# A change to a kernel

A Trainium2 kernel in Tile. Each change is traced through the code before it is run; then its result is given, and at the end why.

## The inputs

The reference program's inputs, by name, type and shape:

~~~text
x: float32 [64, 64, 128]
ctx_1024: float32 [64, 64, 128]
mask_BxSx1_ff1: float32 [64, 64, 1]
mask_BxSx1024_bf0: bool [64, 64, 128]
mask_Bx1xSxS2_if1: int32 [64, 1, 64, 64]
mask_Bx1xSxS2_ik0: int32 [64, 1, 64, 64]
L0_xattn_content_bias: float32 [16, 64]
L0_xattn_position_bias: float32 [16, 64]
L0_xattn_Wq: float32 [128, 1024]
L0_xattn_Wk: float32 [128, 1024]
L0_xattn_Wv: float32 [128, 1024]
L0_xattn_Wr: float32 [128, 1024]
L0_xattn_Wo: float32 [1024, 128]
L0_xattn_ln1_g: float32 [128]
L0_xattn_ln1_b: float32 [128]
L0_xattn_W1: float32 [128, 512]
L0_xattn_b1: float32 [512]
L0_xattn_W2: float32 [512, 128]
L0_xattn_b2: float32 [128]
L0_xattn_ln2_g: float32 [128]
L0_xattn_ln2_b: float32 [128]
L1_xattn_msa_Wv: float32 [8, 8]
L1_xattn_msa_Wk: float32 [8, 8]
L1_xattn_msa_Wq: float32 [8, 8]
L1_xattn_msa_Wo: float32 [128, 128]
L1_xattn_msa_bo: float32 [128]
L1_xattn_ca_Wv: float32 [8, 8]
L1_xattn_ca_Wk: float32 [8, 8]
L1_xattn_ca_Wq: float32 [8, 8]
L1_xattn_ca_Wo: float32 [128, 128]
L1_xattn_ca_bo: float32 [128]
L1_xattn_ff_W1: float32 [512, 128]
L1_xattn_ff_b1: float32 [512]
L1_xattn_ff_W2: float32 [128, 512]
L1_xattn_ff_b2: float32 [128]
L1_xattn_ln1_g: float32 [128]
L1_xattn_ln1_b: float32 [128]
L1_xattn_ln2_g: float32 [128]
L1_xattn_ln2_b: float32 [128]
L1_xattn_ln3_g: float32 [128]
L1_xattn_ln3_b: float32 [128]
L2_xattn_Wt: float32 [128, 128]
L2_xattn_bt: float32 [128]
L2_xattn_Wv: float32 [128, 128]
L2_xattn_bv: float32 [128]
L2_xattn_Wg: float32 [128, 256]
L2_xattn_bg: float32 [128]
L2_xattn_gamma: float32 [128]
L2_xattn_beta: float32 [128]
L3_xattn_sa_ln_g: float32 [128]
L3_xattn_sa_ln_b: float32 [128]
L3_xattn_sa_in_w: float32 [384, 128]
L3_xattn_sa_in_b: float32 [384]
L3_xattn_sa_out_w: float32 [128, 128]
L3_xattn_sa_out_b: float32 [128]
L3_xattn_ca_q_ln_g: float32 [128]
L3_xattn_ca_q_ln_b: float32 [128]
L3_xattn_ca_kv_ln_g: float32 [128]
L3_xattn_ca_kv_ln_b: float32 [128]
L3_xattn_ca_in_w: float32 [384, 128]
L3_xattn_ca_in_b: float32 [384]
L3_xattn_ca_out_w: float32 [128, 128]
L3_xattn_ca_out_b: float32 [128]
L3_xattn_moe_ln_g: float32 [128]
L3_xattn_moe_ln_b: float32 [128]
L3_xattn_router_w: float32 [8, 128]
L3_xattn_router_b: float32 [8]
L3_xattn_e_fc1_w: float32 [8, 512, 128]
L3_xattn_e_fc1_b: float32 [8, 512]
L3_xattn_e_fc2_w: float32 [8, 128, 512]
L3_xattn_e_fc2_b: float32 [8, 128]
~~~

## The kernel

This version passes the check below. Parts that the changes do not touch are left out, as marked.

~~~python
from contextlib import ExitStack
import concourse.bass as bass
import concourse.tile as tile
from concourse import mybir
from concourse.masks import make_identity
from concourse._compat import with_exitstack
F32 = mybir.dt.float32
I32 = mybir.dt.int32
U8 = mybir.dt.uint8
AF = mybir.ActivationFunctionType
ALU = mybir.AluOpType
AX = mybir.AxisListType
P = 128
B = 64
S = 64
D = 128
NB = 8
T = NB * S
NBLK = T // P
NG = B // NB
SB = 4
NP = 8
NE = 8
NFC = 4
NEG = -1.0e30
EPS = 1e-5
_C = {}
_n = 0
for _name, _w in [
    ("cb", 8), ("pb", 8), ("l0_b1", 4), ("npm", 32), ("l1_b1", 4), ("bt", 1), ("bv", 1),
    ("sa_g", 1), ("sa_b", 1), ("cq_g", 1), ("cq_b", 1), ("ckv_g", 1), ("ckv_b", 1),
    ("moe_g", 1), ("moe_b", 1), ("sa_in_b", 3), ("ca_in_b", 3), ("fc1_b", 32),
]:
    _C[_name] = (_n, _n + _w)
    _n += _w
NCOL = _n
_ROWS = [
# ... lines 38 to 42 left out
_R = {name: i * P for i, name in enumerate(_ROWS)}
_RB = len(_ROWS) * P
NROW = _RB + NE
@with_exitstack
def kernel_body(ctx: ExitStack, tc: tile.TileContext, a: dict, out: bass.AP):
    nc = tc.nc
    const = ctx.enter_context(tc.tile_pool(name="const", bufs=1))
    work = ctx.enter_context(tc.tile_pool(name="work", bufs=2))
    dram = ctx.enter_context(tc.tile_pool(name="dram", bufs=3, space=bass.MemoryType.DRAM))
    psc = ctx.enter_context(tc.tile_pool(name="psc", bufs=1, space=bass.MemoryType.PSUM))
    psm = ctx.enter_context(tc.tile_pool(name="psm", bufs=3, space=bass.MemoryType.PSUM))
    psa = ctx.enter_context(tc.tile_pool(name="psa", bufs=1, space=bass.MemoryType.PSUM))
    def ctile(shape, name, dtype=F32):
        return const.tile(shape, dtype, tag=name, name=name)
    def wtile(shape, tag, bufs, dtype=F32):
        return work.tile(shape, dtype, tag=tag, bufs=bufs, name=tag)
    def pmm(name="mm"):
        return psm.tile([P, 512], F32, tag="mm", name=name)
    def psco(k):
        return psc.tile([P, 512], F32, tag=f"sc{k}", name=f"sc{k}")
    def v3(ap, n):
        return ap.rearrange("p (a b) -> p a b", a=n)
    def last(ap, n):
        return ap.unsqueeze(2).to_broadcast([ap.shape[0], ap.shape[1], n])
    def mid(ap, n):
        return ap.unsqueeze(1).to_broadcast([ap.shape[0], n, ap.shape[1]])
    kvs = {}
    def load_group(g):
        kv = wtile([P, NB, 2, S], "kv", 2)
        for j, name in ((1, "xT"), (0, "ctxT")):
            nc.sync.dma_start(
                kv[:, :, j, :],
                a[name][:, g * T : (g + 1) * T].rearrange("d (b i) -> d b i", i=S),
            )
        m8 = wtile([P, NBLK, P], "m8", 2, U8)
        nc.sync.dma_start(
            m8,
            a["mask0"][g * NB : (g + 1) * NB].rearrange("(k b) q j -> (b q) k j", b=2),
        )
        kvs[g] = (kv, m8)
    cols = ctile([P, NCOL], "cols")
    nc.sync.dma_start(cols, a["cols"])
    def col(name, i=0):
        at = _C[name][0] + i
        return cols[:, at : at + 1]
    wq0 = ctile([P, 1024], "wq0")
    wk0 = ctile([P, 1024], "wk0")
    wv0 = ctile([P, 1024], "wv0")
    nc.sync.dma_start(wq0, a["wq0"])
    load_group(0)
    nc.scalar.dma_start(wk0, a["wk0"])
    nc.scalar.dma_start(wv0, a["wv0"])
    wo0 = ctile([P, NP, D], "wo0")
    w1_0 = ctile([P, 512], "w1_0")
    w2_0 = ctile([P, NFC, D], "w2_0")
    rows = ctile([P, NROW], "rows")
    bd_small = ctile([P, 6, 8], "bd_small")
    bd = ctile([P, 6, P], "bd")
    wo1 = ctile([P, 2, D], "wo1")
    ff1 = ctile([P, 512], "ff1")
    ff2 = ctile([P, NFC, D], "ff2")
    w2l = ctile([P, 4, D], "w2l")
    in3 = ctile([P, 2, 3 * D], "in3")
    wo3 = ctile([P, 2, D], "wo3")
    rw = ctile([P, NE], "rw")
    fc2b = ctile([NE, D], "fc2b")
    rT = ctile([P, NP, P], "rT")
    wr0 = [wtile([P, 512], "h1", 6) for _ in range(2)]
    peT = wtile([P, P], "z", 2)
    nc.scalar.dma_start(peT, a["peT"])
    for h in range(2):
        nc.scalar.dma_start(wr0[h], a["wr0"][:, h * 512 : (h + 1) * 512])
    nc.scalar.dma_start(wo0, a["wo0"].rearrange("(p c) d -> c p d", c=P))
    nc.scalar.dma_start(w1_0, a["w1_0"])
    nc.scalar.dma_start(w2_0, a["w2_0"].rearrange("(f c) d -> c f d", c=P))
    nc.scalar.dma_start(rows, a["rows"].to_broadcast([P, NROW]))
    nc.scalar.dma_start(bd_small, a["bd"])
    nc.scalar.dma_start(wo1, a["wo1"])
    nc.scalar.dma_start(ff1, a["ff1"])
    nc.scalar.dma_start(ff2, a["ff2"].rearrange("(f c) d -> c f d", c=P))
    nc.scalar.dma_start(w2l, a["w2l"])
    nc.scalar.dma_start(in3, a["in3"])
    nc.scalar.dma_start(wo3, a["wo3"])
    nc.scalar.dma_start(rw, a["rw"])
    nc.scalar.dma_start(fc2b, a["fc2b"])
    for h in range(2):
        pr = pmm("pr")
        for k in range(4):
            ks = slice(k * P, (k + 1) * P)
            nc.tensor.matmul(pr[:, ks], lhsT=wr0[h][:, ks], rhs=peT, start=True, stop=True)
        nc.vector.tensor_copy(rT[:, 4 * h : 4 * h + 4, :], v3(pr[:, :], 4))
    def row(name, n=P):
        at = _R[name] if name != "rb" else _RB
        return rows[:, at : at + n]
    ident = ctile([P, P], "ident")
    make_identity(nc, ident[:, :])
    hm = ctile([P, 16], "hm")
    nc.vector.tensor_reduce(
        hm, ident.rearrange("p (h e) -> p h e", e=8), axis=AX.X, op=ALU.add
    )
    m4 = ctile([P, 4], "m4")
    nc.vector.tensor_reduce(
        m4, hm.rearrange("p (g j) -> p j g", j=4), axis=AX.X, op=ALU.add
    )
    for i in range(6):
        nc.vector.tensor_tensor(
            bd[:, i, :].rearrange("p (h e) -> p h e", e=8),
            mid(bd_small[:, i, :], 16),
            last(hm[:, :], 8),
            ALU.mult,
        )
    nhalf = ctile([P, NBLK], "nhalf")
    nc.gpsimd.memset(nhalf, -0.5)
    desc = ctile([P, NE], "desc")
    for e in range(NE):
        nc.gpsimd.memset(desc[:, e : e + 1], float(NE - e))
    bqm = ctile([P, 2, 4], "bqm")
    for i, name in enumerate(("sa_in_b", "ca_in_b")):
        nc.vector.tensor_scalar(bqm[:, i, :], m4, col(name), None, ALU.mult)
    vb = ctile([P, NB, 8, 18], "vb")
    nc.gpsimd.memset(vb, 0.0)
    nc.gpsimd.memset(vb[0:64, :, :, 8:9], 1.0)
    nc.gpsimd.memset(vb[64:128, :, :, 17:18], 1.0)
    def transpose4(src):
        pt = pmm("tr4")
        for k in range(NBLK):
            nc.tensor.transpose(pt[:, k * P : (k + 1) * P], src[:, k * P : (k + 1) * P], ident)
        return pt
    def turned(src, tag="T", bufs=3, engine="scalar"):
        pt = transpose4(src)
        t = wtile([P, T], tag, bufs)
        if engine == "scalar":
            nc.scalar.copy(t, pt)
        else:
            nc.vector.tensor_copy(t, pt)
        return t
    def normalise(dst, src, npm=None):
        st = wtile([P, NBLK, 6], "st6", 2)
        mv = wtile([P, NBLK, 2], "mv", 2)
        rs = wtile([P, NBLK], "rs", 2)
        for k in range(NBLK):
            nc.vector.bn_stats(st[:, k, :], src[:, k * P : (k + 1) * P])
        for k in range(NBLK):
            nc.vector.bn_aggr(mv[:, k, :], st[:, k, :])
        nc.vector.tensor_scalar(
            rs, mv[:, :, 1:2].rearrange("p a b -> p (a b)"), EPS, None, ALU.add
        )
        nc.gpsimd.tensor_tensor(rs, rs, nhalf, ALU.pow)
        if npm is not None:
            nc.gpsimd.tensor_tensor(rs, rs, npm, ALU.mult)
        for k in range(NBLK):
            nc.vector.tensor_scalar(
                dst[:, k * P : (k + 1) * P],
                src[:, k * P : (k + 1) * P],
                mv[:, k, 0:1],
                rs[:, k : k + 1],
                ALU.subtract,
                ALU.mult,
            )
    def affine(dst, src, g, b, npm=None):
        nc.gpsimd.tensor_tensor(v3(dst[:, :], NBLK), v3(src[:, :], NBLK), mid(row(g), NBLK), ALU.mult)
        if npm is None:
            nc.gpsimd.tensor_tensor(v3(dst[:, :], NBLK), v3(dst[:, :], NBLK), mid(row(b), NBLK), ALU.add)
        else:
            for k in range(NBLK):
                nc.vector.scalar_tensor_tensor(
                    dst[:, k * P : (k + 1) * P], row(b), npm[:, k : k + 1],
                    dst[:, k * P : (k + 1) * P], op0=ALU.mult, op1=ALU.add,
                )
    def add_row(t, name):
        nc.gpsimd.tensor_tensor(v3(t[:, :], NBLK), v3(t[:, :], NBLK), mid(row(name), NBLK), ALU.add)
    def project(srcT, w):
        ps = pmm("proj")
        nc.tensor.matmul(ps if srcT.ndim == 2 else v3(ps[:, :], NB), lhsT=w, rhs=srcT, start=True, stop=True)
        return ps
    def tokens_by(srcT, w, n=1):
        ps = pmm("tok")
        for k in range(NBLK):
            for c in range(n):
                nc.tensor.matmul(
                    ps[:, k * P : (k + 1) * P],
                    lhsT=srcT(c)[:, k * P : (k + 1) * P],
                    rhs=w(c),
                    start=(c == 0),
                    stop=(c == n - 1),
                )
        return ps
    def feed_forward(srcT, w1, b1, w2):
        hs = []
        for c in range(NFC):
            ps = project(srcT, w1[:, c * P : (c + 1) * P])
            h = wtile([P, T], "h1", 6)
            if c % 2:
                nc.scalar.activation(h, ps, AF.Relu, bias=col(b1, c))
            else:
                nc.vector.tensor_scalar(h, ps, col(b1, c), 0.0, ALU.add, ALU.max)
            hs.append(h)
        return tokens_by(lambda c: hs[c], lambda c: w2[:, c, :], NFC)
    def small_heads(qT, kvT, wq, wk, wv, wo, scale, bias=None, maskb=None):
        psq = project(qT, wq)
        qv = wtile([P, NB, 2, 2, S], "qv", 1)
# ... lines 244 to 259 left out
        kT = wtile([P, T], "kT1", 2)
# ... lines 261 to 286 left out
        for hb in range(2):
# ... lines 288 to 325 left out
                pT = wtile([P, 512], "pT", 5)
# ... lines 327 to 332 left out
            for i in range(4):
                b = 4 * hb + i
                qp = slice(64 * (b % 2), 64 * (b % 2) + 64)
                for g in range(4):
                    for s2 in range(2):
                        at = (i // 2) * 144 + (2 * g + s2) * 18
                        nc.tensor.matmul(
                            av[qp, at : at + 18],
                            lhsT=pTs[g][:, i * P + s2 * S : i * P + (s2 + 1) * S],
                            rhs=vb[:, b, 2 * g + s2, :],
                            start=True,
                            stop=True,
                        )
            av4 = av[:, 0:288].rearrange("p (k c) -> p k c", c=9)
            rec = wtile([P, 32], "rec", 2)
            nc.vector.reciprocal(rec, av4[:, :, 8:9].rearrange("p k c -> p (k c)"))
            nc.vector.tensor_tensor(
                o[:, hb * 256 : (hb + 1) * 256].rearrange("p (k c) -> p k c", c=8),
                av4[:, :, 0:8],
                last(rec[:, :], 8),
                ALU.mult,
            )
        oT = turned(o)
        return tokens_by(lambda c: oT, lambda c: wo)
    def l0_front(g, p, kv, maskb):
        cs = slice(p * P, (p + 1) * P)
        psq = project(kv[:, :, 1, :], wq0[:, cs])
        qc = wtile([P, T], "qc", 2)
        qp = wtile([P, T], "qp", 2)
        nc.scalar.activation(qp, psq, AF.Identity, bias=col("pb", p))
        nc.vector.tensor_scalar(qc, psq, col("cb", p), None, ALU.add)
        pbd = [psco(2), psco(3)]
        for k in range(NBLK):
            for r in range(2):
                rp = slice(64 * r, 64 * r + 64)
                nc.tensor.matmul(
                    pbd[r][:, k * P : (k + 1) * P],
                    lhsT=qp[rp, k * P : (k + 1) * P],
                    rhs=rT[rp, p, :],
                    start=True,
                    stop=True,
                )
        st = wtile([P, 8, P + 1], "stage", 1)
        nc.gpsimd.memset(st[:, :, 0:1], 0.0)
        nc.vector.tensor_copy(st[:, 0:4, 1 : P + 1], v3(pbd[0][:, :], 4))
        nc.scalar.copy(st[:, 4:8, 1 : P + 1], v3(pbd[1][:, :], 4))
        scr = dram.tile([8, P * (P + 1)], F32, tag="scr", name="scr")
        nc.sync.dma_start(scr.rearrange("k (p c) -> p k c", c=P + 1), st)
        sk = wtile([P, 8, P], "skew", 2)
        for b2 in range(2):
            at = b2 * S * (P + 1) + S
            nc.sync.dma_start(
                sk[64 * b2 : 64 * b2 + 64, :, :],
                scr[:, at : at + S * P].rearrange("k (i j) -> i k j", j=P),
            )
        kT = wtile([P, NB, P], "kT0", 2)
        v = wtile([P, NB, P], "v0", 2)
        for hb in range(2):
            hs = slice(4 * hb, 4 * hb + 4)
            psk = pmm("psk")
            nc.tensor.matmul(
                psk, lhsT=wk0[:, cs], rhs=kv[:, hs, :, :].rearrange("p b c i -> p (b c i)"),
                start=True, stop=True,
            )
            if hb:
                nc.vector.tensor_copy(kT[:, hs, :], v3(psk[:, :], 4))
            else:
                nc.scalar.copy(kT[:, hs, :], v3(psk[:, :], 4))
            psv = pmm("psv0")
            for i in range(4):
                nc.tensor.matmul(
                    psv[:, i * P : (i + 1) * P],
                    lhsT=kv[:, 4 * hb + i, :, :].rearrange("p c i -> p (c i)"),
                    rhs=wv0[:, cs],
                    start=True,
                    stop=True,
                )
            if hb:
                nc.scalar.copy(v[:, hs, :], v3(psv[:, :], 4))
            else:
                nc.vector.tensor_copy(v[:, hs, :], v3(psv[:, :], 4))
        for r in range(2):
            nc.gpsimd.tensor_tensor(sk[:, 4 * r : 4 * r + 4, :], sk[:, 4 * r : 4 * r + 4, :], maskb, ALU.add)
        return qc, kT, v, sk
    def l0_back(p, qc, kT, v, sk, acc):
        psc2 = [psco(0), psco(1)]
        for b in range(NB):
            for r in range(2):
                rp = slice(64 * r, 64 * r + 64)
                bp = slice(64 * (b % 2), 64 * (b % 2) + 64)
                nc.tensor.matmul(
                    psc2[r][bp, (b // 2) * P : (b // 2 + 1) * P],
                    lhsT=qc[rp, b * S : (b + 1) * S],
                    rhs=kT[rp, b, :],
                    start=True,
                    stop=True,
                )
        av = pmm("av0")
        for r in range(2):
            s = wtile([P, NBLK, P], "s", 5)
            nm = wtile([P, NBLK], "nm", 4)
            sm = wtile([P, NBLK], "sm", 4)
            nc.vector.tensor_tensor(s, v3(psc2[r][:, :], 4), sk[:, 4 * r : 4 * r + 4, :], ALU.add)
            nc.vector.tensor_reduce(nm, s, axis=AX.X, op=ALU.max, negate=True)
            nc.vector.tensor_scalar(nm, nm, 0.125, None, ALU.mult)
            for k in range(NBLK):
                nc.scalar.activation(
                    s[:, k, :], s[:, k, :], AF.Exp, scale=0.125,
                    bias=nm[:, k : k + 1], accum_out=sm[:, k : k + 1],
                )
            nc.vector.reciprocal(sm, sm)
            nc.gpsimd.tensor_tensor(s, s, last(sm[:, :], P), ALU.mult)
            pt = pmm("pt0")
            for k in range(NBLK):
                nc.tensor.transpose(pt[:, k * P : (k + 1) * P], s[:, k, :], ident)
            pT = wtile([P, T], "pT", 5)
            if r:
                nc.vector.tensor_copy(pT, pt)
            else:
                nc.scalar.copy(pT, pt)
            rp = slice(64 * r, 64 * r + 64)
            for b in range(NB):
                nc.tensor.matmul(
                    av[rp, b * S : (b + 1) * S],
                    lhsT=v[:, b, rp],
                    rhs=pT[:, b * S : (b + 1) * S],
                    start=True,
                    stop=True,
                )
        cx = wtile([P, T], "cx", 2)
        nc.vector.tensor_copy(cx, av)
        nc.tensor.matmul(acc, lhsT=wo0[:, p, :], rhs=cx, start=(p == 0), stop=(p == NP - 1))
    def layer0(g, kv, m8):
        maskb = wtile([P, NBLK, P], "mb0", 1)
        nc.vector.tensor_scalar(maskb, m8, NEG, None, ALU.mult)
        npm = cols[:, _C["npm"][0] + NBLK * g : _C["npm"][0] + NBLK * (g + 1)]
        acc = psa.tile([P, T], F32, tag="acc", name="acc")
        front = l0_front(g, 0, kv, maskb)
        for p in range(NP):
            ahead = l0_front(g, p + 1, kv, maskb) if p + 1 < NP else None
            l0_back(p, *front, acc)
            front = ahead
        zT = wtile([P, T], "T", 3)
        nc.vector.tensor_tensor(
            v3(zT[:, :], NB), v3(acc[:, :], NB), kv[:, :, 1, :], ALU.add
        )
        pz = transpose4(zT)
        o1 = wtile([P, T], "res", 3)
        normalise(o1, pz, npm)
        affine(o1, o1, "l0_g1", "l0_be1", npm)
        o1T = turned(o1)
        pf = feed_forward(o1T, w1_0, "l0_b1", w2_0)
        add_row(o1, "l0_b2")
        z = wtile([P, T], "z", 2)
        nc.vector.tensor_tensor(z, pf, o1, ALU.add)
        normalise(z, z, npm)
        x1 = wtile([P, T], "res", 3)
        affine(x1, z, "l0_g2", "l0_be2", npm)
        return x1
    def residual_ln(ps, x, bo, g, b):
        add_row(x, bo)
        z = wtile([P, T], "z", 2)
        nc.vector.tensor_tensor(z, ps, x, ALU.add)
        normalise(z, z)
        y = wtile([P, T], "res", 3)
        affine(y, z, g, b)
        return y
    def load_mask(g, name):
        mi = wtile([P, NB, S], "mi", 1, I32)
        for s2 in range(2):
            nc.sync.dma_start(
                mi[64 * s2 : 64 * s2 + 64, :, :],
                a[name][g * NB : (g + 1) * NB].rearrange("b o q k -> q (b o) k"),
            )
        mb = wtile([P, NB, S], "mb", 2)
        nc.vector.tensor_scalar(mb, mi, 0.0, NEG, ALU.is_equal, ALU.mult)
        return mb
    def layer1(g, x1, kv):
        mself = load_mask(g, "mask_tgt")
        mcross = load_mask(g, "mask_src")
        sc = 1.0 / float(D) ** 0.5
        xT = turned(x1)
        ps = small_heads(
            xT[:, :], v3(xT[:, :], NB), bd[:, 2, :], bd[:, 1, :], bd[:, 0, :], wo1[:, 0, :], sc, maskb=mself
        )
        y = residual_ln(ps, x1, "msa_bo", "l1_g1", "l1_be1")
        yT = turned(y)
        ps = small_heads(
            yT[:, :], kv[:, :, 0, :], bd[:, 5, :], bd[:, 4, :], bd[:, 3, :], wo1[:, 1, :], sc, maskb=mcross
        )
        y2 = residual_ln(ps, y, "ca_bo", "l1_g2", "l1_be2")
        y2T = turned(y2)
        ps = feed_forward(y2T, ff1, "l1_b1", ff2)
        return residual_ln(ps, y2, "ff_b2", "l1_g3", "l1_be3")
    def layer2(x2, kv):
        wt, wv, wgt, wgv = (w2l[:, i, :] for i in range(4))
        x2T = turned(x2)
        pool = wtile([P, NB], "pool", 1)
        nc.vector.tensor_reduce(pool, kv[:, :, 0, :], axis=AX.X, op=ALU.add)
        nc.vector.tensor_scalar(pool, pool, 1.0 / S, None, ALU.mult)
        pv = pmm("pv")
        nc.tensor.matmul(pv[0:NB, 0:D], lhsT=pool, rhs=wv, start=True, stop=True)
        vp = wtile([NB, D], "vp", 1)
        nc.vector.tensor_tensor(vp, pv[0:NB, 0:D], row("l2_bv")[0:NB, :], ALU.add)
        pv2 = pmm("pv2")
        nc.tensor.matmul(pv2[:, 0:NB], lhsT=wv, rhs=pool, start=True, stop=True)
        vpT = wtile([P, NB], "vpT", 1)
        nc.vector.tensor_scalar(vpT, pv2[:, 0:NB], col("bv"), None, ALU.add)
        ptp = project(x2T, wt)
        tpT = wtile([P, T], "T", 3)
        nc.scalar.activation(tpT, ptp, AF.Identity, bias=col("bt"))
        pa = pmm("pa")
        nc.tensor.matmul(pa[0:NB, :], lhsT=vpT, rhs=tpT, start=True, stop=True)
        eye = last(ident[0:NB, 0:NB], S)
        rwd = wtile([NB, NB, S], "rwd", 1)
        nc.vector.tensor_tensor(rwd, v3(pa[0:NB, :], NB), eye, ALU.mult)
        ag = wtile([NB, S], "ag", 1)
        nc.vector.tensor_reduce(ag, rwd.rearrange("p b l -> p l b"), axis=AX.X, op=ALU.add)
        am = wtile([NB, 2], "am", 1)
        nc.vector.tensor_reduce(am[:, 0:1], ag, axis=AX.X, op=ALU.max)
        nc.vector.tensor_scalar(ag, ag, am[:, 0:1], None, ALU.subtract)
        nc.scalar.activation(ag, ag, AF.Exp, scale=2.0, accum_out=am[:, 1:2])
        nc.vector.reciprocal(am[:, 1:2], am[:, 1:2])
        nc.vector.tensor_scalar(ag, ag, am[:, 1:2], None, ALU.mult)
        nc.vector.tensor_tensor(rwd, mid(ag[:, :], NB), eye, ALU.mult)
        rw2 = rwd.rearrange("p b l -> p (b l)")
        pw = pmm("pw")
        nc.tensor.matmul(pw, lhsT=vp, rhs=rw2, start=True, stop=True)
        wvT = wtile([P, T], "T", 3)
        nc.scalar.copy(wvT, pw)
        pw2 = pmm("pw2")
        for k in range(NBLK):
            nc.tensor.matmul(
                pw2[:, k * P : (k + 1) * P], lhsT=rw2[:, k * P : (k + 1) * P], rhs=vp, start=True, stop=True
            )
        wvt = wtile([P, T], "wvt", 1)
        nc.scalar.copy(wvt, pw2)
        pg = tokens_by(lambda c: (tpT, wvT)[c], lambda c: (wgt, wgv)[c], 2)
        gt = wtile([P, T], "z", 2)
        nc.vector.tensor_tensor(v3(gt[:, :], NBLK), v3(pg[:, :], NBLK), mid(row("l2_bg"), NBLK), ALU.add)
        nc.scalar.activation(gt, gt, AF.Tanh, scale=0.5)
        nc.vector.tensor_scalar(gt, gt, 0.5, 0.5, ALU.mult, ALU.add)
        nc.gpsimd.tensor_tensor(gt, gt, wvt, ALU.mult)
        nc.vector.tensor_tensor(gt, gt, x2, ALU.add)
        normalise(gt, gt)
        y = wtile([P, T], "res", 3)
        affine(y, gt, "l2_ga", "l2_be")
        return y
    def ln_turned(src, g, b, tag="T", bufs=3):
        z = wtile([P, T], "z", 2)
        normalise(z, src)
        pt = transpose4(z)
        t = wtile([P, T], tag, bufs)
        nc.scalar.activation(t, pt, AF.Identity, scale=col(g), bias=col(b))
        return t
    def layer3(x3, kv):
        sc = 1.0 / float(8) ** 0.5
        qT = ln_turned(x3, "sa_g", "sa_b")
        ps = small_heads(
            qT[:, :], v3(qT[:, :], NB), in3[:, 0, 0:D], in3[:, 0, D : 2 * D], in3[:, 0, 2 * D :],
            wo3[:, 0, :], sc, bias=(0, "sa_in_b", "sa_bv"),
        )
        add_row(x3, "sa_ob")
        x4 = wtile([P, T], "res", 3)
        nc.vector.tensor_tensor(x4, ps, x3, ALU.add)
        ctxT = wtile([P, T], "T", 3)
        nc.gpsimd.tensor_copy(v3(ctxT[:, :], NB), kv[:, :, 0, :])
        pc = transpose4(ctxT)
        kvT = ln_turned(pc, "ckv_g", "ckv_b")
        qT = ln_turned(x4, "cq_g", "cq_b")
        ps = small_heads(
            qT[:, :], v3(kvT[:, :], NB), in3[:, 1, 0:D], in3[:, 1, D : 2 * D], in3[:, 1, 2 * D :],
            wo3[:, 1, :], sc, bias=(1, "ca_in_b", "ca_bv"),
        )
        add_row(x4, "ca_ob")
        x5 = wtile([P, T], "x5", SB)
        nc.vector.tensor_tensor(x5, ps, x4, ALU.add)
        hT = ln_turned(x5, "moe_g", "moe_b", "hT", SB)
        gates = router(hT)
        pgt = pmm("pgt")
        for k in range(NBLK):
            nc.tensor.transpose(pgt[0:NE, k * P : (k + 1) * P], gates[:, k, :], ident)
        gT = wtile([NE, T], "gT", 1)
        nc.vector.tensor_copy(gT, pgt[0:NE, :])
        pb = tokens_by(lambda c: gT, lambda c: fc2b)
        nc.vector.tensor_tensor(x5, pb, x5, ALU.add)
        return x5, hT, gates
    def router(hT):
        pl = pmm("pl")
        for k in range(NBLK):
            nc.tensor.matmul(
                pl[:, k * NE : (k + 1) * NE], lhsT=hT[:, k * P : (k + 1) * P], rhs=rw, start=True, stop=True
            )
        lg = wtile([P, NBLK, NE], "lg", 1)
        nc.vector.tensor_tensor(lg, v3(pl[:, 0 : NBLK * NE], NBLK), mid(row("rb", NE), NBLK), ALU.add)
        tops, hots = [], []
        cand = wtile([P, NBLK, NE], "cand", 1)
        ci = wtile([P, NBLK], "ci", 1)
        for n in range(2):
            top = wtile([P, NBLK], f"top{n}", 1)
            hot = wtile([P, NBLK, NE], f"hot{n}", 1)
            nc.vector.tensor_reduce(top, lg, axis=AX.X, op=ALU.max)
            nc.vector.tensor_tensor(cand, lg, last(top[:, :], NE), ALU.is_equal)
            nc.vector.tensor_tensor(cand, cand, mid(desc[:, :], NBLK), ALU.mult)
            nc.vector.tensor_reduce(ci, cand, axis=AX.X, op=ALU.max)
            nc.vector.tensor_tensor(hot, cand, last(ci[:, :], NE), ALU.is_equal)
            if n == 0:
                nc.vector.scalar_tensor_tensor(lg, hot, NEG, lg, op0=ALU.mult, op1=ALU.add)
            tops.append(top)
            hots.append(hot)
        e2 = wtile([P, NBLK], "e2", 1)
        g1 = wtile([P, NBLK], "g1", 1)
        nc.vector.tensor_tensor(e2, tops[1], tops[0], ALU.subtract)
        nc.scalar.activation(e2, e2, AF.Exp)
        nc.vector.tensor_scalar(g1, e2, 1.0, None, ALU.add)
        nc.vector.reciprocal(g1, g1)
        nc.vector.tensor_tensor(e2, e2, g1, ALU.mult)
        gates = wtile([P, NBLK, NE], "gates", SB)
        nc.vector.tensor_tensor(gates, hots[0], last(g1[:, :], NE), ALU.mult)
        nc.vector.tensor_tensor(hots[1], hots[1], last(e2[:, :], NE), ALU.mult)
        nc.vector.tensor_tensor(gates, gates, hots[1], ALU.add)
        return gates
    def experts(groups, done):
        for e in range(NE):
            f1 = wtile([P, 512], "fc1", 2)
            f2 = wtile([P, NFC, D], "fc2", 2)
            nc.sync.dma_start(f1, a["fc1"][e])
            nc.sync.dma_start(f2, a["fc2"][e].rearrange("(f c) d -> c f d", c=P))
            for g in groups:
                x5, hT, gates = done[g]
                hs = []
                for c in range(NFC):
                    ps = project(hT, f1[:, c * P : (c + 1) * P])
                    h = wtile([P, T], "h1", 6)
                    nc.scalar.activation(h, ps, AF.Gelu, bias=col("fc1_b", e * NFC + c))
                    hs.append(h)
                po = tokens_by(lambda c: hs[c], lambda c: f2[:, c, :], NFC)
                for k in range(NBLK):
                    ks = slice(k * P, (k + 1) * P)
                    nc.vector.scalar_tensor_tensor(
                        x5[:, ks], po[:, ks], gates[:, k, e : e + 1], x5[:, ks], op0=ALU.mult, op1=ALU.add
                    )
                if e == NE - 1:
                    nc.sync.dma_start(
                        out[g * NBLK : (g + 1) * NBLK].rearrange("k p d -> p k d"), v3(x5[:, :], NBLK)
                    )
    for sb in range(NG // SB):
        groups = range(sb * SB, (sb + 1) * SB)
        done = {}
        for g in groups:
            if g + 1 < NG:
                load_group(g + 1)
            kv, m8 = kvs.pop(g)
            x1 = layer0(g, kv, m8)
            x2 = layer1(g, x1, kv)
            x3 = layer2(x2, kv)
            done[g] = layer3(x3, kv)
        experts(groups, done)
def kernel(**inputs):
    import numpy as np
    import concourse.bacc as _bacc
    from concourse.bass_utils import run_bass_kernel_spmd as _run
    i = {k: np.asarray(v) for k, v in inputs.items()}
    L0, L1, L2, L3 = ({k[9:]: v for k, v in i.items() if k.startswith(f"L{n}_xattn_")} for n in range(4))
    def by_part(v):
        return np.asarray(v).reshape(-1, P).T
    c = {
        "cb": by_part(L0["content_bias"]), "pb": by_part(L0["position_bias"]),
        "l0_b1": by_part(L0["b1"]), "npm": by_part(i["mask_BxSx1_ff1"]),
        "l1_b1": by_part(L1["ff_b1"]), "bt": by_part(L2["bt"]), "bv": by_part(L2["bv"]),
        "sa_g": by_part(L3["sa_ln_g"]), "sa_b": by_part(L3["sa_ln_b"]),
        "cq_g": by_part(L3["ca_q_ln_g"]), "cq_b": by_part(L3["ca_q_ln_b"]),
        "ckv_g": by_part(L3["ca_kv_ln_g"]), "ckv_b": by_part(L3["ca_kv_ln_b"]),
        "moe_g": by_part(L3["moe_ln_g"]), "moe_b": by_part(L3["moe_ln_b"]),
        "sa_in_b": by_part(L3["sa_in_b"]), "ca_in_b": by_part(L3["ca_in_b"]),
        "fc1_b": by_part(L3["e_fc1_b"]),
# ... lines 709 to 722 left out
    arrays = {
# ... lines 724 to 733 left out
        "bd": np.stack([np.tile(L1[n].T, (16, 1)) for n in names], axis=1),
# ... lines 735 to 744 left out
    aps = {
        k[3:]: nc.dram_tensor(k, v.shape, mybir.dt.from_np(v.dtype), kind="ExternalInput").ap()
        for k, v in arrays.items()
    }
    out = nc.dram_tensor("out_0", (B * S // P, P, D), F32, kind="ExternalOutput").ap()
# ... lines 750 to 754 left out
~~~

## The check

Each version is built for the chip and then run in the instruction-level simulator with its race detector on. The run must end, and the outputs must be finite and agree with the reference within bounds. A version can fail by a data race, a semaphore race, a deadlock, NaN or inf, wrong values, a read of memory that it has not written, or a refusal by the build. The simulator fills memory that was never written with NaN and refuses most reads of bytes that still belong to an earlier tile. Tile gives a tile its slot at its first write; tiles of one tag take their slots in the order in which the code first writes them, while other ready work may be reordered; a deadlock over slots is found when the kernel is built. The race detector takes semaphore waits and drains, with what follows from them, as order. Queue order serves between TensorE's matmuls and transposes, except in the row-tile case below; on another engine it does not order a compute instruction's write after an earlier compute instruction's read, whatever the distance. It also counts as data races, when nothing orders them, two engines on one PSUM bank and 32-partition quadrant, reads included; two matmuls from different row tiles of one tiling mode into one bank and quadrant; and two Pool instructions in which different Q7 cores both read or both write the same 16 partitions, the cores being counted from each operand's start partition. A wait on an engine's compute instruction covers its earlier compute instructions. Most reads of SBUF or PSUM bytes last written under another tensor's name are refused, padding included.

## Change 1, to the kernel above

~~~diff
--- before.py
+++ after.py
@@ -18,7 +18,6 @@
 T = NB * S
 NBLK = T // P
 NG = B // NB
-SB = 4
 NP = 8
 NE = 8
 NFC = 4
@@ -47,54 +46,50 @@
 def kernel_body(ctx: ExitStack, tc: tile.TileContext, a: dict, out: bass.AP):
     nc = tc.nc
     const = ctx.enter_context(tc.tile_pool(name="const", bufs=1))
-    work = ctx.enter_context(tc.tile_pool(name="work", bufs=2))
-    dram = ctx.enter_context(tc.tile_pool(name="dram", bufs=3, space=bass.MemoryType.DRAM))
-    psc = ctx.enter_context(tc.tile_pool(name="psc", bufs=1, space=bass.MemoryType.PSUM))
-    psm = ctx.enter_context(tc.tile_pool(name="psm", bufs=3, space=bass.MemoryType.PSUM))
-    psa = ctx.enter_context(tc.tile_pool(name="psa", bufs=1, space=bass.MemoryType.PSUM))
+    dram = ctx.enter_context(tc.tile_pool(name="dram", bufs=4, space=bass.MemoryType.DRAM))
+    pools = {}
     def ctile(shape, name, dtype=F32):
         return const.tile(shape, dtype, tag=name, name=name)
     def wtile(shape, tag, bufs, dtype=F32):
-        return work.tile(shape, dtype, tag=tag, bufs=bufs, name=tag)
+        return pools["work"].tile(shape, dtype, tag=tag, bufs=bufs, name=tag)
     def pmm(name="mm"):
-        return psm.tile([P, 512], F32, tag="mm", name=name)
+        return pools["psm"].tile([P, 512], F32, tag="mm", name=name)
     def psco(k):
-        return psc.tile([P, 512], F32, tag=f"sc{k}", name=f"sc{k}")
+        return pools["psc"].tile([P, 512], F32, tag=f"sc{k}", name=f"sc{k}")
+    class stage:
+        def __init__(self, name, **psum):
+            self.name, self.psum = name, psum
+        def __enter__(self):
+            self.stack = ExitStack()
+            enter = self.stack.enter_context
+            pools["work"] = enter(tc.tile_pool(name=f"{self.name}_work", bufs=2))
+            for k, n in self.psum.items():
+                pools[k] = enter(tc.tile_pool(name=f"{self.name}_{k}", bufs=n, space=bass.MemoryType.PSUM))
+        def __exit__(self, *e):
+            self.stack.close()
     def v3(ap, n):
         return ap.rearrange("p (a b) -> p a b", a=n)
     def last(ap, n):
         return ap.unsqueeze(2).to_broadcast([ap.shape[0], ap.shape[1], n])
     def mid(ap, n):
         return ap.unsqueeze(1).to_broadcast([ap.shape[0], n, ap.shape[1]])
-    kvs = {}
-    def load_group(g):
-        kv = wtile([P, NB, 2, S], "kv", 2)
+    cols = ctile([P, NCOL], "cols")
+    nc.sync.dma_start(cols, a["cols"])
+    def col(name, i=0):
+        at = _C[name][0] + i
+        return cols[:, at : at + 1]
+    def load_kv(g):
+        kv = wtile([P, NB, 2, S], "kv", 3)
         for j, name in ((1, "xT"), (0, "ctxT")):
             nc.sync.dma_start(
                 kv[:, :, j, :],
                 a[name][:, g * T : (g + 1) * T].rearrange("d (b i) -> d b i", i=S),
             )
-        m8 = wtile([P, NBLK, P], "m8", 2, U8)
-        nc.sync.dma_start(
-            m8,
-            a["mask0"][g * NB : (g + 1) * NB].rearrange("(k b) q j -> (b q) k j", b=2),
-        )
-        kvs[g] = (kv, m8)
-    cols = ctile([P, NCOL], "cols")
-    nc.sync.dma_start(cols, a["cols"])
-    def col(name, i=0):
-        at = _C[name][0] + i
-        return cols[:, at : at + 1]
-    wq0 = ctile([P, 1024], "wq0")
-    wk0 = ctile([P, 1024], "wk0")
-    wv0 = ctile([P, 1024], "wv0")
-    nc.sync.dma_start(wq0, a["wq0"])
-    load_group(0)
-    nc.scalar.dma_start(wk0, a["wk0"])
-    nc.scalar.dma_start(wv0, a["wv0"])
-    wo0 = ctile([P, NP, D], "wo0")
-    w1_0 = ctile([P, 512], "w1_0")
-    w2_0 = ctile([P, NFC, D], "w2_0")
+        return kv
+    def load_ctx(g):
+        ct = wtile([P, NB, S], "ctx", 3)
+        nc.sync.dma_start(ct, a["ctxT"][:, g * T : (g + 1) * T].rearrange("d (b i) -> d b i", i=S))
+        return ct
     rows = ctile([P, NROW], "rows")
     bd_small = ctile([P, 6, 8], "bd_small")
     bd = ctile([P, 6, P], "bd")
@@ -106,15 +101,6 @@
     wo3 = ctile([P, 2, D], "wo3")
     rw = ctile([P, NE], "rw")
     fc2b = ctile([NE, D], "fc2b")
-    rT = ctile([P, NP, P], "rT")
-    wr0 = [wtile([P, 512], "h1", 6) for _ in range(2)]
-    peT = wtile([P, P], "z", 2)
-    nc.scalar.dma_start(peT, a["peT"])
-    for h in range(2):
-        nc.scalar.dma_start(wr0[h], a["wr0"][:, h * 512 : (h + 1) * 512])
-    nc.scalar.dma_start(wo0, a["wo0"].rearrange("(p c) d -> c p d", c=P))
-    nc.scalar.dma_start(w1_0, a["w1_0"])
-    nc.scalar.dma_start(w2_0, a["w2_0"].rearrange("(f c) d -> c f d", c=P))
     nc.scalar.dma_start(rows, a["rows"].to_broadcast([P, NROW]))
     nc.scalar.dma_start(bd_small, a["bd"])
     nc.scalar.dma_start(wo1, a["wo1"])
@@ -125,12 +111,6 @@
     nc.scalar.dma_start(wo3, a["wo3"])
     nc.scalar.dma_start(rw, a["rw"])
     nc.scalar.dma_start(fc2b, a["fc2b"])
-    for h in range(2):
-        pr = pmm("pr")
-        for k in range(4):
-            ks = slice(k * P, (k + 1) * P)
-            nc.tensor.matmul(pr[:, ks], lhsT=wr0[h][:, ks], rhs=peT, start=True, stop=True)
-        nc.vector.tensor_copy(rT[:, 4 * h : 4 * h + 4, :], v3(pr[:, :], 4))
     def row(name, n=P):
         at = _R[name] if name != "rb" else _RB
         return rows[:, at : at + n]
@@ -143,6 +123,10 @@
     m4 = ctile([P, 4], "m4")
     nc.vector.tensor_reduce(
         m4, hm.rearrange("p (g j) -> p j g", j=4), axis=AX.X, op=ALU.add
+    )
+    cbd = ctile([P, NP], "cbd")
+    nc.vector.tensor_tensor(
+        cbd, cols[:, _C["cb"][0] : _C["cb"][1]], cols[:, _C["pb"][0] : _C["pb"][1]], ALU.subtract
     )
     for i in range(6):
         nc.vector.tensor_tensor(
@@ -354,13 +338,14 @@
             )
         oT = turned(o)
         return tokens_by(lambda c: oT, lambda c: wo)
-    def l0_front(g, p, kv, maskb):
+    def l0_rel(w, g, p, kv, maskb):
+        wq0, wk0, wv0, wo0, rT = w
         cs = slice(p * P, (p + 1) * P)
         psq = project(kv[:, :, 1, :], wq0[:, cs])
-        qc = wtile([P, T], "qc", 2)
         qp = wtile([P, T], "qp", 2)
+        qc = wtile([P, T], "qc", 4)
         nc.scalar.activation(qp, psq, AF.Identity, bias=col("pb", p))
-        nc.vector.tensor_scalar(qc, psq, col("cb", p), None, ALU.add)
+        nc.vector.tensor_scalar(qc, qp, cbd[:, p : p + 1], None, ALU.add)
         pbd = [psco(2), psco(3)]
         for k in range(NBLK):
             for r in range(2):
@@ -372,21 +357,27 @@
                     start=True,
                     stop=True,
                 )
-        st = wtile([P, 8, P + 1], "stage", 1)
+        st = wtile([P, 8, P + 1], "stage", 3)
         nc.gpsimd.memset(st[:, :, 0:1], 0.0)
         nc.vector.tensor_copy(st[:, 0:4, 1 : P + 1], v3(pbd[0][:, :], 4))
         nc.scalar.copy(st[:, 4:8, 1 : P + 1], v3(pbd[1][:, :], 4))
         scr = dram.tile([8, P * (P + 1)], F32, tag="scr", name="scr")
         nc.sync.dma_start(scr.rearrange("k (p c) -> p k c", c=P + 1), st)
-        sk = wtile([P, 8, P], "skew", 2)
+        sk = wtile([P, 8, P], "skew", 4)
         for b2 in range(2):
             at = b2 * S * (P + 1) + S
             nc.sync.dma_start(
                 sk[64 * b2 : 64 * b2 + 64, :, :],
                 scr[:, at : at + S * P].rearrange("k (i j) -> i k j", j=P),
             )
-        kT = wtile([P, NB, P], "kT0", 2)
-        v = wtile([P, NB, P], "v0", 2)
+        for r in range(2):
+            nc.gpsimd.tensor_tensor(sk[:, 4 * r : 4 * r + 4, :], sk[:, 4 * r : 4 * r + 4, :], maskb, ALU.add)
+        return qc, sk
+    def l0_kv(w, p, kv):
+        wq0, wk0, wv0, wo0, rT = w
+        cs = slice(p * P, (p + 1) * P)
+        kT = wtile([P, NB, P], "kT0", 3)
+        v = wtile([P, NB, P], "v0", 3)
         for hb in range(2):
             hs = slice(4 * hb, 4 * hb + 4)
             psk = pmm("psk")
@@ -411,10 +402,8 @@
                 nc.scalar.copy(v[:, hs, :], v3(psv[:, :], 4))
             else:
                 nc.vector.tensor_copy(v[:, hs, :], v3(psv[:, :], 4))
-        for r in range(2):
-            nc.gpsimd.tensor_tensor(sk[:, 4 * r : 4 * r + 4, :], sk[:, 4 * r : 4 * r + 4, :], maskb, ALU.add)
-        return qc, kT, v, sk
-    def l0_back(p, qc, kT, v, sk, acc):
+        return kT, v
+    def l0_soft(qc, kT, sk):
         psc2 = [psco(0), psco(1)]
         for b in range(NB):
             for r in range(2):
@@ -427,9 +416,9 @@
                     start=True,
                     stop=True,
                 )
-        av = pmm("av0")
+        out = []
         for r in range(2):
-            s = wtile([P, NBLK, P], "s", 5)
+            s = wtile([P, NBLK, P], "s", 6)
             nm = wtile([P, NBLK], "nm", 4)
             sm = wtile([P, NBLK], "sm", 4)
             nc.vector.tensor_tensor(s, v3(psc2[r][:, :], 4), sk[:, 4 * r : 4 * r + 4, :], ALU.add)
@@ -442,42 +431,96 @@
                 )
             nc.vector.reciprocal(sm, sm)
             nc.gpsimd.tensor_tensor(s, s, last(sm[:, :], P), ALU.mult)
+            out.append(s)
+        return out
+    def l0_out(w, p, ss, v, acc):
+        wq0, wk0, wv0, wo0, rT = w
+        pTs = []
+        for r in range(2):
             pt = pmm("pt0")
             for k in range(NBLK):
-                nc.tensor.transpose(pt[:, k * P : (k + 1) * P], s[:, k, :], ident)
-            pT = wtile([P, T], "pT", 5)
+                nc.tensor.transpose(pt[:, k * P : (k + 1) * P], ss[r][:, k, :], ident)
+            pT = wtile([P, T], "pT", 4)
             if r:
                 nc.vector.tensor_copy(pT, pt)
             else:
                 nc.scalar.copy(pT, pt)
-            rp = slice(64 * r, 64 * r + 64)
-            for b in range(NB):
+            pTs.append(pT)
+        av = pmm("av0")
+        for b in range(NB):
+            for r in range(2):
+                rp = slice(64 * r, 64 * r + 64)
                 nc.tensor.matmul(
                     av[rp, b * S : (b + 1) * S],
                     lhsT=v[:, b, rp],
-                    rhs=pT[:, b * S : (b + 1) * S],
+                    rhs=pTs[r][:, b * S : (b + 1) * S],
                     start=True,
                     stop=True,
                 )
         cx = wtile([P, T], "cx", 2)
         nc.vector.tensor_copy(cx, av)
         nc.tensor.matmul(acc, lhsT=wo0[:, p, :], rhs=cx, start=(p == 0), stop=(p == NP - 1))
-    def layer0(g, kv, m8):
-        maskb = wtile([P, NBLK, P], "mb0", 1)
-        nc.vector.tensor_scalar(maskb, m8, NEG, None, ALU.mult)
+    def first_layer():
+        wq0 = wtile([P, 1024], "wq0", 1)
+        wk0 = wtile([P, 1024], "wk0", 1)
+        wv0 = wtile([P, 1024], "wv0", 1)
+        wo0 = wtile([P, NP, D], "wo0", 1)
+        rT = wtile([P, NP, P], "rT", 1)
+        w1_0 = wtile([P, 512], "w1_0", 1)
+        w2_0 = wtile([P, NFC, D], "w2_0", 1)
+        wr0 = [wtile([P, 512], "h1", 6) for _ in range(2)]
+        peT = wtile([P, P], "z", 2)
+        nc.sync.dma_start(wq0, a["wq0"])
+        nc.scalar.dma_start(peT, a["peT"])
+        for h in range(2):
+            nc.scalar.dma_start(wr0[h], a["wr0"][:, h * 512 : (h + 1) * 512])
+        nc.sync.dma_start(wk0, a["wk0"])
+        nc.sync.dma_start(wv0, a["wv0"])
+        nc.scalar.dma_start(wo0, a["wo0"].rearrange("(p c) d -> c p d", c=P))
+        nc.scalar.dma_start(w1_0, a["w1_0"])
+        nc.scalar.dma_start(w2_0, a["w2_0"].rearrange("(f c) d -> c f d", c=P))
+        for h in range(2):
+            pr = pmm("pr")
+            for k in range(4):
+                ks = slice(k * P, (k + 1) * P)
+                nc.tensor.matmul(pr[:, ks], lhsT=wr0[h][:, ks], rhs=peT, start=True, stop=True)
+            nc.vector.tensor_copy(rT[:, 4 * h : 4 * h + 4, :], v3(pr[:, :], 4))
+        w = (wq0, wk0, wv0, wo0, rT)
+        n, held, groups = NG * NP, {}, {}
+        for t in range(-3, n):
+            if t >= 0:
+                g, p = divmod(t, NP)
+                if p == 0:
+                    groups[g]["acc"] = pools["psa"].tile([P, T], F32, tag="acc", name="acc")
+                qc, sk, kT, v, ss = held.pop(t)
+                l0_out(w, p, ss, v, groups[g]["acc"])
+                if p == NP - 1:
+                    x1s[g] = l0_end(g, groups[g]["kv"], groups[g]["acc"], w1_0, w2_0)
+            if 0 <= t + 1 < n:
+                qc, sk, kT, v = held[t + 1]
+                held[t + 1] = (qc, sk, kT, v, l0_soft(qc, kT, sk))
+            if 0 <= t + 2 < n:
+                g, p = divmod(t + 2, NP)
+                held[t + 2] += l0_kv(w, p, groups[g]["kv"])
+            if t + 3 < n:
+                g, p = divmod(t + 3, NP)
+                if p == 0:
+                    m8 = wtile([P, NBLK, P], "m8", 2, U8)
+                    maskb = wtile([P, NBLK, P], "mb0", 2)
+                    groups[g] = {"kv": load_kv(g), "maskb": maskb}
+                    nc.sync.dma_start(
+                        m8, a["mask0"][g * NB : (g + 1) * NB].rearrange("(k b) q j -> (b q) k j", b=2)
+                    )
+                    nc.vector.tensor_scalar(maskb, m8, NEG, None, ALU.mult)
+                held[t + 3] = l0_rel(w, g, p, groups[g]["kv"], groups[g]["maskb"])
+    def l0_end(g, kv, acc, w1_0, w2_0):
         npm = cols[:, _C["npm"][0] + NBLK * g : _C["npm"][0] + NBLK * (g + 1)]
-        acc = psa.tile([P, T], F32, tag="acc", name="acc")
-        front = l0_front(g, 0, kv, maskb)
-        for p in range(NP):
-            ahead = l0_front(g, p + 1, kv, maskb) if p + 1 < NP else None
-            l0_back(p, *front, acc)
-            front = ahead
         zT = wtile([P, T], "T", 3)
         nc.vector.tensor_tensor(
             v3(zT[:, :], NB), v3(acc[:, :], NB), kv[:, :, 1, :], ALU.add
         )
         pz = transpose4(zT)
-        o1 = wtile([P, T], "res", 3)
+        o1 = wtile([P, T], "res", 2)
         normalise(o1, pz, npm)
         affine(o1, o1, "l0_g1", "l0_be1", npm)
         o1T = turned(o1)
@@ -486,7 +529,7 @@
         z = wtile([P, T], "z", 2)
         nc.vector.tensor_tensor(z, pf, o1, ALU.add)
         normalise(z, z, npm)
-        x1 = wtile([P, T], "res", 3)
+        x1 = ctile([P, T], f"x{g}")
         affine(x1, z, "l0_g2", "l0_be2", npm)
         return x1
     def residual_ln(ps, x, bo, g, b):
@@ -518,7 +561,7 @@
         y = residual_ln(ps, x1, "msa_bo", "l1_g1", "l1_be1")
         yT = turned(y)
         ps = small_heads(
-            yT[:, :], kv[:, :, 0, :], bd[:, 5, :], bd[:, 4, :], bd[:, 3, :], wo1[:, 1, :], sc, maskb=mcross
+            yT[:, :], kv, bd[:, 5, :], bd[:, 4, :], bd[:, 3, :], wo1[:, 1, :], sc, maskb=mcross
         )
         y2 = residual_ln(ps, y, "ca_bo", "l1_g2", "l1_be2")
         y2T = turned(y2)
@@ -528,7 +571,7 @@
         wt, wv, wgt, wgv = (w2l[:, i, :] for i in range(4))
         x2T = turned(x2)
         pool = wtile([P, NB], "pool", 1)
-        nc.vector.tensor_reduce(pool, kv[:, :, 0, :], axis=AX.X, op=ALU.add)
+        nc.vector.tensor_reduce(pool, kv, axis=AX.X, op=ALU.add)
         nc.vector.tensor_scalar(pool, pool, 1.0 / S, None, ALU.mult)
         pv = pmm("pv")
         nc.tensor.matmul(pv[0:NB, 0:D], lhsT=pool, rhs=wv, start=True, stop=True)
@@ -585,7 +628,7 @@
         t = wtile([P, T], tag, bufs)
         nc.scalar.activation(t, pt, AF.Identity, scale=col(g), bias=col(b))
         return t
-    def layer3(x3, kv):
+    def layer3(g, x3, kv):
         sc = 1.0 / float(8) ** 0.5
         qT = ln_turned(x3, "sa_g", "sa_b")
         ps = small_heads(
@@ -595,9 +638,7 @@
         add_row(x3, "sa_ob")
         x4 = wtile([P, T], "res", 3)
         nc.vector.tensor_tensor(x4, ps, x3, ALU.add)
-        ctxT = wtile([P, T], "T", 3)
-        nc.gpsimd.tensor_copy(v3(ctxT[:, :], NB), kv[:, :, 0, :])
-        pc = transpose4(ctxT)
+        pc = transpose4(kv.rearrange("p b i -> p (b i)"))
         kvT = ln_turned(pc, "ckv_g", "ckv_b")
         qT = ln_turned(x4, "cq_g", "cq_b")
         ps = small_heads(
@@ -605,10 +646,14 @@
             wo3[:, 1, :], sc, bias=(1, "ca_in_b", "ca_bv"),
         )
         add_row(x4, "ca_ob")
-        x5 = wtile([P, T], "x5", SB)
+        x5 = x1s[g]
         nc.vector.tensor_tensor(x5, ps, x4, ALU.add)
-        hT = ln_turned(x5, "moe_g", "moe_b", "hT", SB)
-        gates = router(hT)
+        hT = pools["mid"].tile([P, T], F32, tag=f"hT{g}", name=f"hT{g}")
+        z = wtile([P, T], "z", 2)
+        normalise(z, x5)
+        pt = transpose4(z)
+        nc.scalar.activation(hT, pt, AF.Identity, scale=col("moe_g"), bias=col("moe_b"))
+        gates = router(g, hT)
         pgt = pmm("pgt")
         for k in range(NBLK):
             nc.tensor.transpose(pgt[0:NE, k * P : (k + 1) * P], gates[:, k, :], ident)
@@ -617,7 +662,7 @@
         pb = tokens_by(lambda c: gT, lambda c: fc2b)
         nc.vector.tensor_tensor(x5, pb, x5, ALU.add)
         return x5, hT, gates
-    def router(hT):
+    def router(g, hT):
         pl = pmm("pl")
         for k in range(NBLK):
             nc.tensor.matmul(
@@ -647,7 +692,7 @@
         nc.vector.tensor_scalar(g1, e2, 1.0, None, ALU.add)
         nc.vector.reciprocal(g1, g1)
         nc.vector.tensor_tensor(e2, e2, g1, ALU.mult)
-        gates = wtile([P, NBLK, NE], "gates", SB)
+        gates = pools["mid"].tile([P, NBLK, NE], F32, tag=f"gates{g}", name=f"gates{g}")
         nc.vector.tensor_tensor(gates, hots[0], last(g1[:, :], NE), ALU.mult)
         nc.vector.tensor_tensor(hots[1], hots[1], last(e2[:, :], NE), ALU.mult)
         nc.vector.tensor_tensor(gates, gates, hots[1], ALU.add)
@@ -676,18 +721,22 @@
                     nc.sync.dma_start(
                         out[g * NBLK : (g + 1) * NBLK].rearrange("k p d -> p k d"), v3(x5[:, :], NBLK)
                     )
-    for sb in range(NG // SB):
-        groups = range(sb * SB, (sb + 1) * SB)
-        done = {}
-        for g in groups:
+    x1s = {}
+    with stage("l0", psc=1, psm=3, psa=1):
+        first_layer()
+    pools["mid"] = ctx.enter_context(tc.tile_pool(name="mid", bufs=1))
+    done = {}
+    with stage("att", psc=1, psm=4):
+        ctxs = {0: load_ctx(0)}
+        for g in range(NG):
             if g + 1 < NG:
-                load_group(g + 1)
-            kv, m8 = kvs.pop(g)
-            x1 = layer0(g, kv, m8)
-            x2 = layer1(g, x1, kv)
-            x3 = layer2(x2, kv)
-            done[g] = layer3(x3, kv)
-        experts(groups, done)
+                ctxs[g + 1] = load_ctx(g + 1)
+            ct = ctxs.pop(g)
+            x2 = layer1(g, x1s[g], ct)
+            x3 = layer2(x2, ct)
+            done[g] = layer3(g, x3, ct)
+    with stage("moe", psm=6):
+        experts(range(NG), done)
 def kernel(**inputs):
     import numpy as np
     import concourse.bacc as _bacc
~~~

### Trace

1. Hunks in order.
- `SB` goes; pools become per-`stage`; `dram` gets 4 bufs.
- `load_kv` ("kv", 3), `load_ctx` ("ctx", 3); layer-0 weights leave `const`.
- New `cbd` = cb − pb.
- `l0_rel`: `qc` read from `qp`; "qc" 4, "stage" 3, "skew" 4; mask add moved here.
- `l0_kv`: "kT0", "v0" 3. `l0_soft`: "s" 6.
- `l0_out`: "pT" 4, `av` taken after both `pt`, matmuls interleaved over r.
- `first_layer`: weights in the work pool, pipeline t = −3..63, "m8" and "mb0" 2.
- `l0_end`: "res" 2, `x1` is `ctile` `x{g}`.
- Layers 1 to 3 take `ct`; `x5 = x1s[g]`; `hT{g}` and `gates{g}` in "mid".
- Driver: stages l0, att, moe.

2. PSUM banks. l0: sc0 to sc3 (4) + psm 3 + psa 1 = 8. att: psm 4 plus the psc tags of `small_heads`. Those lines are left out; the old kernel shows tags sc0 to sc3 and had 8 banks in all, so at most 4 + 4 = 8. moe: 6. Every stage fits.

3. SBUF for l0, per partition. `const` tags: cols 424 B; rows len(_ROWS)·512 + 32 B; bd_small 192 B; bd 3 KiB; wo1 1; ff1 2; ff2 2; w2l 2; in3 3; wo3 1; rw 32 B; fc2b 0.5; ident 0.5; vb 8·8·18·4 = 4608 B; hm, m4, cbd, nhalf, desc, bqm about 0.25; x0 to x7 16. `_ROWS` is left out. The printed names are l0_g1, l0_be1, l0_b2, l0_g2, l0_be2, msa_bo, ca_bo, ff_b2, six l1_g/be, l2_bv, l2_bg, l2_ga, l2_be, sa_bv, ca_bv, sa_ob, ca_ob: 22 rows, 11 KiB. `const` comes to about 47.4 KiB.

4. l0 work, in KiB: wq0, wk0, wv0, wo0, rT 20; w1_0, w2_0 4; h1 12; z 4; m8 1; mb0 4; kv 3·4 = 12; qp 4; qc 8; stage 3·4128 B = 12.1; skew 16; kT0 12; v0 12; s 12; pT 8; cx 4; T 6; res 4; nm, sm, st6, mv, rs about 0.5. The sum is about 155.6, and with `const` about 203. The Trainium skill, SBUF — State Buffer, gives about 208 KiB usable, so the margin is near 5 KiB and the sum is redone in bytes.

5. Bytes, each tile rounded up to 32. Work: 20480 + 4096 + 12288 + 4096 + 1024 + 4096 + 12288 + 4096 + 8192 + 12384 + 16384 + 12288 + 12288 + 12288 + 8192 + 4096 + 6144 + 4096 = 158816; nm 128, sm 128, st6 192, mv 64, rs 64 bring 159392. Const: 448 + 11296 + 192 + 3072 + 1024 + 2048 + 2048 + 2048 + 3072 + 1024 + 32 + 512 + 512 + 4608 + 16384 = 48320, small tiles 224, giving 48544. Total 207936 against about 208 KiB. About 5056 B remain, room for nine more rows of 512 B. att drops the layer-0 tags and adds mid 17 KiB and ctx 6; moe is smaller.

6. `qc`: (psq + pb) + (cb − pb) = psq + cb up to fp32 rounding. `cb` and `pb` are each 8 wide, NP = 8, `cols` is loaded earlier. `psq` now has the single reader `nc.scalar.activation(qp, psq, ...)`. Both inputs of the `cbd` subtraction start at partition 0.

7. Can the pipeline deadlock on slots? Code order in trip t: out(t), soft(t+1), kv(t+2), rel(t+3).
- t = −3: rel(0). t = −2: kv(0), rel(1); `held[0] += l0_kv` gives (qc, sk, kT, v). t = −1: soft(0), kv(1), rel(2). t = 0: pop of a 5-tuple, out(0).
- qc and skew at rel(t+3): those of t+2 and t+3 are unread, 2 of 4.
- v0 at kv(t+2): t+1 and t+2 live, 2 of 3. kT0: only t+2.
- s: 2 written in soft(t+1), read in out(t+1), 6 slots.
- kv of group 1 loads at t = 5; group 0 is last read in `l0_end` at t = 7; 2 of 3. mb0 of group 0 is last read by rel(7) at t = 4.
- acc of group 1 is first written at t = 8, after `zT` reads acc at t = 7.
- t = 61 skips rel, t = 62 skips kv, t = 63 skips soft and ends group 7.
Each slot's previous reader stands earlier in code.

8. The mm ring in `l0_out`: pt, pt, av; each `pt` is freed by its copy. In `l0_end`, T holds zT and o1T, res holds only o1. h1: wr0 (2) is freed by the `pr` matmuls, then 4 of 6. peT in "z" is freed likewise.

9. Interleaved `av` matmuls: `av[rp, b * S : (b + 1) * S]`, `lhsT=v[:, b, rp]`. K spans all 128 partitions, so these are column tiles, not row tiles; r = 0 writes quadrants 0 and 1, r = 1 quadrants 2 and 3. The Trainium skill, PSUM — Partial Sum Buffer, says the first-matmul flag clears bits, not data, and that different column tiles may share a bank. Each is start and stop, so all 128 × 512 values survive for `tensor_copy(cx, av)`. The accumulating `acc` has its own bank.

10. Moved Pool adds on `sk`: they read the two skew DMAs and `maskb`, tracked tiles written earlier in code. All operands start at partition 0, so each Q7 core keeps its own 16 partitions. `st` has column 0 set by the memset on every new tile. The skew reads end at 64·129 + 64 + 8192 = 16512 = P·(P+1), inside `scr`.

11. `ct` is [P, NB, S], the shape of `kv[:, :, 0, :]`, and filled wholly by its DMA. `kv.rearrange("p b i -> p (b i)")` is contiguous, [128, 512]. `layer1` passes the whole tile to `small_heads`, whose use of `kvT` is left out. ctx has g and g+1 live, 2 of 3.

12. `x5 = x1s[g]`: is x1 still needed? `layer1` reads it in `turned(x1)`, changes it in `add_row`, reads it into `z`; nothing later uses it. `tensor_tensor(x5, ps, x4, ALU.add)` writes the same tile, so Tile tracks the write after those reads, and it also depends on them through x4. The inline normalise, transpose and activation equal `ln_turned`. In att, res holds at most x4 and its predecessor plus one, within 3.

13. New pools on old bytes: mid, att and moe tiles land where l0 tiles lay. `hT`, `gates`, `ct`, `f1`, `f2` are each written whole before any read. "mid" opens after l0 closes and outlasts att and moe, so pools nest. First writes rely on Tile's releases of the closed pool; how those are ordered across pools is not traced here. `experts` covers groups 0 to 7 and stores at e = 7.

14. Weighing. No fault is certain on the printed lines. First met would be an SBUF refusal, closed by 207936 against about 208 KiB unless `_ROWS` is much longer. Next is a race on reused pool space. The riskiest new access is the overwrite of `x{g}`, closed by its dependence on x4 in `tensor_tensor(x5, ps, x4, ALU.add)`. The version is expected to pass.

Verdict before the run: it passes the check (chance of passing: 72 in 100).

### Result

The version passed the check. It also gave the right result on a Trainium2 chip.

## Why change 1 passed

A near version read memory that it had not written, or went out of bounds:

~~~text
RuntimeError: Attempt to read data for sbuf tensor bd_small_63 (id: 8) accessed memory that's uninitialized
~~~

From that version to this one:

~~~diff
--- before.py
+++ after.py
@@ -102,15 +102,14 @@
     rw = ctile([P, NE], "rw")
     fc2b = ctile([NE, D], "fc2b")
-    def load_constants():
-        nc.scalar.dma_start(rows, a["rows"].to_broadcast([P, NROW]))
-        nc.scalar.dma_start(bd_small, a["bd"])
-        nc.scalar.dma_start(wo1, a["wo1"])
-        nc.scalar.dma_start(ff1, a["ff1"])
-        nc.scalar.dma_start(ff2, a["ff2"].rearrange("(f c) d -> c f d", c=P))
-        nc.scalar.dma_start(w2l, a["w2l"])
-        nc.scalar.dma_start(in3, a["in3"])
-        nc.scalar.dma_start(wo3, a["wo3"])
-        nc.scalar.dma_start(rw, a["rw"])
-        nc.scalar.dma_start(fc2b, a["fc2b"])
+    nc.scalar.dma_start(rows, a["rows"].to_broadcast([P, NROW]))
+    nc.scalar.dma_start(bd_small, a["bd"])
+    nc.scalar.dma_start(wo1, a["wo1"])
+    nc.scalar.dma_start(ff1, a["ff1"])
+    nc.scalar.dma_start(ff2, a["ff2"].rearrange("(f c) d -> c f d", c=P))
+    nc.scalar.dma_start(w2l, a["w2l"])
+    nc.scalar.dma_start(in3, a["in3"])
+    nc.scalar.dma_start(wo3, a["wo3"])
+    nc.scalar.dma_start(rw, a["rw"])
+    nc.scalar.dma_start(fc2b, a["fc2b"])
     def row(name, n=P):
         at = _R[name] if name != "rb" else _RB
@@ -476,10 +475,9 @@
         for h in range(2):
             nc.scalar.dma_start(wr0[h], a["wr0"][:, h * 512 : (h + 1) * 512])
-        nc.scalar.dma_start(wk0, a["wk0"])
-        nc.scalar.dma_start(wv0, a["wv0"])
+        nc.sync.dma_start(wk0, a["wk0"])
+        nc.sync.dma_start(wv0, a["wv0"])
         nc.scalar.dma_start(wo0, a["wo0"].rearrange("(p c) d -> c p d", c=P))
         nc.scalar.dma_start(w1_0, a["w1_0"])
         nc.scalar.dma_start(w2_0, a["w2_0"].rearrange("(f c) d -> c f d", c=P))
-        load_constants()
         for h in range(2):
             pr = pmm("pr")
~~~

The riskiest part of the change is moving loads out of the prologue into `first_layer`. Tile makes a read wait on a write only when the write is traced before it. This rule comes from the code order and the message, not from a skill page.

Every layer-0 constant whose load moved (`wq0`, `wk0`, `wv0`, `wo0`, `w1_0`, `w2_0`, `wr0`, `peT`) is first read inside `first_layer` or the functions it calls, after its `dma_start`. `bd_small` could not move the same way. The prologue loop `for i in range(6)` reads `mid(bd_small[:, i, :], 16)` to build `bd`, before `first_layer()` is called. The line that keeps this right is `nc.scalar.dma_start(bd_small, a["bd"])`, left above that loop as in the original kernel.

The near version put that load in `load_constants()` and called it from `first_layer`. The six VectorE reads were then traced with no earlier writer to wait on, and the message reports an uninitialized read of `bd_small_63`. It does not name the reader, but the prologue is printed whole, and this loop is the only reader of `bd_small` traced before the `load_constants()` call. The other nine constants have no printed reader in the prologue. The queue used for `wk0` and `wv0` has no bearing on the fault. The near version on a chip: not run.

The trace in hindsight. Step 5 (SBUF space) and step 7 (slots) supported the verdict, but neither is what separates this version from the near one. Step 6 checked load order for `cols`, but no step checked `bd_small`.

Step 3 is false in "cols 424 B": NCOL is 104, so 416 B. Step 5 carries the error as "448", where 416 is already a multiple of 32. The const sum is 48512, not "48544". The total is 207904, not "207936", also quoted in step 14. The margin is about 4,900 B, not "5056 B".

Steps 2, 3 and 11 rested on left-out lines (`small_heads`, `_ROWS`), and step 13 on a guess about reuse across pools. The pass settles SBUF space, PSUM banks and pool reuse for the check, and the chip run gave right values.

To carry over. When loads in a Tile kernel move into a later function or stage, find the first traced reader of each moved tile, prologue code that derives constants included. Confirm that its `dma_start` is still traced before that reader.
